# A change to a kernel

A Trainium2 kernel in raw Bass. Each change is traced through the code before it is run; then its result is given, and at the end why.

## The inputs

From the reference program:

~~~python
kernel_name = 'mk_hybrid_d1_jaxref_r8_3297d6'
~~~

The reference program's inputs, by name, type and shape:

~~~text
L0_attn_a_x: float32 [8, 256, 128]
L0_attn_a_W_qkv: float32 [384, 128]
L0_attn_a_b_qkv: float32 [384]
L0_attn_a_W_out: float32 [128, 128]
L0_attn_a_b_out: float32 [128]
L0_attn_b_attention_mask: float32 [4, 128]
L0_attn_b_rel_embeddings: float32 [64, 128]
L0_attn_b_Wq: float32 [128, 128]
L0_attn_b_bq: float32 [128]
L0_attn_b_Wk: float32 [128, 128]
L0_attn_b_bk: float32 [128]
L0_attn_b_Wv: float32 [128, 128]
L0_attn_b_bv: float32 [128]
L0_attn_b_Wo: float32 [128, 128]
L0_attn_b_bo: float32 [128]
L0_attn_b_ln_scale: float32 [128]
L0_attn_b_ln_bias: float32 [128]
L0_ffn_W_base: float32 [128, 128]
L0_ffn_b_base: float32 [128]
L0_ffn_Wd1: float32 [8, 128, 32]
L0_ffn_bd1: float32 [8, 32]
L0_ffn_Wd2: float32 [8, 32, 128]
L0_ffn_bd2: float32 [8, 128]
L0_ffn_Wa_down: float32 [8, 128, 64]
L0_ffn_ba_down: float32 [8, 64]
L0_ffn_Wa_up: float32 [8, 64, 128]
L0_ffn_ba_up: float32 [8, 128]
~~~

## The kernel

This version passes the check below. Parts that the changes do not touch are left out, as marked.

~~~python
from contextlib import ExitStack
import numpy as np
import concourse.bass as bass
from concourse import mybir
from concourse.alu_op_type import AluOpType as ALU
F32 = mybir.dt.float32
BF16 = mybir.dt.bfloat16
ACT = mybir.ActivationFunctionType
AX = mybir.AxisListType
P = 128
D = 128
NH = 16
DH = D // NH
SEQ = 256
NB = 2
# ... lines 16 to 18 left out
NG = NB * 2
NCH = NG * NH // HC
BH = NB * NH
VC = 32
PARTS = 3
KS = PARTS * PARTS * DH
NE, HE, R = 8, 32, 64
SELW = R + D + 1
SPAN, MAX_REL = 32, 64
NIDX = 32
CEN_C, CEN_P = SPAN + SPAN // 2 - 1, SPAN - SPAN // 2 + 1
EPS_LN, EPS_B = 1e-5, 1e-7
SCALE_A = 1.0 / float(np.sqrt(np.float32(DH)))
SCALE_B = 1.0 / float(np.sqrt(np.float32(3 * DH)))
RELW = 2 * SEQ
def relative_buckets():
    rel = np.arange(-(SEQ - 1), SEQ)
    mid = SPAN // 2
    a = np.where((rel < mid) & (rel > -mid), mid - 1, np.abs(rel)).astype(np.float32)
    steps = np.log(a / np.float32(mid)) / np.log(np.float32((MAX_REL - 1) / mid)) * np.float32(mid - 1)
    log_pos = np.ceil(steps.astype(np.float32)) + mid
    return np.where(a <= mid, a, log_pos * np.sign(rel)).astype(np.int32)
def constant_table():
    bucket = dict(zip(range(-(SEQ - 1), SEQ), relative_buckets()))
    order_c = list(range(0, 16)) + list(range(48, 64))
    order_p = list(range(0, 17)) + list(range(49, 64))
    ohc = np.zeros((P, RELW), np.float32)
    ohp = np.zeros((P, RELW), np.float32)
    for r, _ in bucket.items():
        c = int(np.clip(bucket[r] + SPAN, 0, 2 * SPAN - 1))
        p = int(np.clip(-bucket[-r] + SPAN, 0, 2 * SPAN - 1))
        for part in range(PARTS):
            if c != CEN_C:
                ohc[part * NIDX + order_c.index(c), SEQ - 1 - r] = 1.0
            if p != CEN_P:
                ohp[part * NIDX + order_p.index(p), SEQ - 1 + r] = 1.0
    mask = np.zeros((P, NH), np.float32)
    for p in range(P):
        h = p % NH
        mask[p, (h % 4) * 4 + h // 4] = 1.0
    iota = np.broadcast_to(np.arange(NE, dtype=np.float32), (P, NE))
    return np.ascontiguousarray(np.concatenate([np.eye(P, dtype=np.float32), mask, iota, ohc, ohp], axis=1))
C_ID, C_MASK = 0, P
C_IOTA = C_MASK + NH
CW = C_IOTA + NE
class Signal:
    def __init__(self, sem, keys, step=1):
        self.sem, self.step = sem, step
        self.place = {k: n + 1 for n, k in enumerate(keys)}
        assert len(self.place) == len(keys)
    def at(self, key):
        return self.place[key] * self.step
PAIRS = 8 // NB
CHUNKS = [(L, p, i) for L in "ab" for p in range(PAIRS) for i in range(NCH)]
NUMBER = {c: g for g, c in enumerate(CHUNKS)}
POS_BUFS = 3
POS = 8
DJ = 8
def group(n):
    L, p, i = CHUNKS[HC * n]
    m = i // HC
    return (L, p, m // 2, m % 2) if L == "a" else (L, p, m % 2, m // 2)
def front_steps(L, p):
    slots = [[("norm1", L, p)], [], [("norm2", L, p)], [], [("xt", L, p)], [], [("q", L, p)], [("k", L, p)], []]
    if L == "b":
        for n in range(POS + 1):
            slots.append(([("att", p, n)] if n < POS else []) + ([("att_late", p, n - 1)] if n else []))
        slots += [[("v", L, p)], [], []]
    slots += [[("split1", L, p)], [], []]
    if L == "a":
        slots += [[("v", L, p)]]
    return slots + [[("split2", L, p), ("load_qk", L, p)]]
def ffn_steps(s, p):
    slots = [[("norm1", s, p)], [], [], [("norm2", s, p)], [], [("xt", s, p)], [], [("h", s, p, 0)], [("h", s, p, 1)], []]
    slots += [[("rec", s, p, e)] + ([("square", s, p, e - 1)] if e else []) for e in range(NE)]
    slots += [[("square", s, p, NE - 1)], [], [("loss", s, p)]] + [[("pick", s, p, n)] for n in range(4)]
    slots += [[], [], [("act", s, p)], [], [], [("ffo", s, p)]]
    if s == "g":
        slots.append([("store", p)])
    return slots
def inner_steps(p):
    return [[("norm1", "n", p)], [], [("norm2", "n", p), ("inner", p)], []]
BANK_JOBS = ("xt", "q", "k", "att", "v", "h", "rec", "loss", "act", "ffo", "OB", "OT", "OP")
JOB_GAP, ATT_GAP = 1, 2
def make_plan():
    last = PAIRS - 1
    assert PAIRS == 4
    sides = {
        ("a", 0): [(0, front_steps("a", 1))],
        ("a", 1): [(0, front_steps("a", 2)), (16, ffn_steps("f", 0))],
        ("a", 2): [(0, front_steps("a", 3)), (0, ffn_steps("f", 1))],
        ("a", 3): [(0, front_steps("b", 0)), (16, ffn_steps("f", 2))],
        ("b", 0): [(6, front_steps("b", 1)), (0, ffn_steps("f", 3))],
        ("b", 1): [(20, inner_steps(0)), (0, front_steps("b", 2)), (0, ffn_steps("g", 0))],
        ("b", 2): [(20, inner_steps(1)), (0, front_steps("b", 3)), (0, ffn_steps("g", 1))],
        ("b", 3): [(20, inner_steps(2)), (0, ffn_steps("g", 2))],
    }
    plan = [s for slot in front_steps("a", 0) for s in slot] + [("v_copy", "a", 0)]
    due = []
    done = set()
    count = start = last_job = 0
    side = []
    def emit(steps, side):
        nonlocal count, due, last_job
        plan.extend(steps)
        count += 1
        steps_due = [s for when, s in sorted(d for d in due if d[0] <= count)]
        plan.extend(steps_due)
        due = [d for d in due if d[0] > count]
        for s in steps:
            if s[0] == "PV" and s[3] % HC == HC - 1:
                n = NUMBER[s[1:]] // HC
                plan.append(("OM", n))
                due += [(count + 3, ("OB", n)), (count + 6, ("OT", n)), (count + 9, ("OP", n))]
        for step in steps_due:
            if step[0] in BANK_JOBS:
                last_job = count
        if side:
            jobs = [s[0] for s in side[0][1] if s[0] in BANK_JOBS]
            gap = ATT_GAP if jobs == ["att"] else JOB_GAP
            if count - start >= side[0][0] and (not jobs or count - last_job >= gap):
                plan.extend(side.pop(0)[1])
                if jobs:
                    last_job = count
    def weigh(g):
        if g < 0 or g in done:
            return []
        done.add(g)
        nxt = [("v_copy",) + CHUNKS[g + 1][:2]] if g % NCH == NCH - 1 and g + 1 < len(CHUNKS) else []
        return [("PV",) + CHUNKS[g]] + nxt
    turned = set()
    def turn(g):
        if g < 0 or g in turned:
            return []
        turned.add(g)
        return [("T",) + CHUNKS[g]]
    for L in "ab":
        for p in range(PAIRS):
            start = count
            side = [(0, slot) for _, slot in side]
            side += [(first, slot) for first, slots in sides[L, p] for slot in slots]
            for i in range(NCH):
                g = NUMBER[L, p, i]
                if L == "b" and i % (NCH // 2) == 0:
                    jobs = [(p, i * 2 // NCH, c, j) for c in "cp" for j in range(DJ)]
                    for m, key in enumerate(jobs):
                        emit([("D",) + key], side)
                        if m == 1:
                            emit(turn(g - 1), side)
                        if m == 3:
                            emit(weigh(g - 2), side)
                        if m == 6:
                            emit(weigh(g - 1), side)
                emit([("S", L, p, i)], side)
                for steps in (turn(g - 1), weigh(g - 2)):
                    if steps:
                        emit(steps, side)
    emit(turn(len(CHUNKS) - 1), side)
    emit(weigh(len(CHUNKS) - 2), side)
    emit(weigh(len(CHUNKS) - 1), side)
    while due:
        emit([], side)
    for _, slot in side:
        plan.extend(slot)
    for slot in inner_steps(last) + ffn_steps("g", last):
        plan.extend(slot)
    return plan
def build(nc, t):
    with ExitStack() as ctx:
        def sb(name, shape, dt=F32):
            return ctx.enter_context(nc.sbuf_tensor(name, shape, dt))
        def sem(name):
            return ctx.enter_context(nc.semaphore(name))
        cst = sb("cst", [P, CW])
        ident = cst[:, C_ID:C_ID + P]
        iota = cst[:, C_IOTA:C_IOTA + NE]
        oh_c = sb("oh_c", [P, RELW], BF16)
        oh_p = sb("oh_p", [P, RELW], BF16)
        ones = sb("ones", [P, P])
        neg_half = sb("neg_half", [P, NT])
        wq, wk, wv, wo = ({L: sb(f"{n}_{L}", [P, D]) for L in "ab"} for n in ("wq", "wk", "wv", "wo"))
        bq, bk = ({L: sb(f"{n}_{L}", [P, 1]) for L in "ab"} for n in ("bq", "bk"))
        bv, bo = ({L: sb(f"{n}_{L}", [P, D]) for L in "ab"} for n in ("bv", "bo"))
        centre = sb("centre", [P, 2])
        ln_s, ln_b = sb("ln_s", [P, D]), sb("ln_b", [P, D])
        pos_w = {y: sb(f"pos_w_{y}", [P, 4, NIDX, 4]) for y in "cp"}
        w_base = sb("w_base", [P, D])
        wd1 = sb("wd1", [P, NE, HE])
        bd1 = sb("bd1", [P, 2])
        wd2 = sb("wd2", [P, NE // 4, D])
        bd2 = sb("bd2", [P, NE])
        w_all = sb("w_all", [P, NE, SELW])
        x = sb("x", [P, PAIRS, NT, D])
        xn = sb("xn", [P, 2, NT, D])
        xnT = sb("xnT", [P, TOK])
        stats = sb("stats", [P, NT, 6])
        mv = sb("mv", [P, NT, 2])
        ve = sb("ve", [P, NT])
        rstd = sb("rstd", [P, NT])
        parts = sb("parts", [P, PARTS * POS_BUFS * TOK], BF16)
        qk_parts = parts[:, 0:PARTS * 2 * TOK].rearrange("p (s n t) -> p s n t", s=PARTS, n=2)
        att_parts = parts[:].rearrange("p (n s g t) -> p n s g t", n=POS_BUFS, s=PARTS, g=2)
        v = sb("v", [P, NT, NH, VC])
# ... lines 222 to 238 left out
        att = {y: sb(f"att_{y}", [PARTS * NIDX, NB, NH, SEQ], BF16) for y in "cp"}
# ... lines 240 to 384 left out
        m_jobs = [s for s in plan if s[0] in ("xt", "q", "k", "att", "v", "h", "rec", "loss", "act", "ffo", "OB", "OT", "OP")
                  and not (s[0] == "att" and s[2] >= POS)]
# ... lines 387 to 436 left out
        diff_ready = signal("diff_ready", order("rec"))
# ... lines 438 to 472 left out
        def take_m(pe, job):
            n = m_place[job]
            if n >= 2:
# ... lines 476 to 487 left out
                else:
                    read_out = {"xt": xnT_ready, "att": pos_rest_ready, "v": new_v_ready, "h": hidden_ready,
                                "rec": diff_ready, "ffo": ffn_added}[kind]
# ... lines 491 to 511 left out
        with nc.Block() as block:
            @block.sync
            def _(sp):
# ... lines 515 to 545 left out
                def load_positions(p, c, b):
# ... lines 547 to 552 left out
                    sp.dma_start(att["cp"[c]][:, b].rearrange("r h t -> r (h t)"),
# ... lines 554 to 579 left out
            def _(pe):
# ... lines 581 to 598 left out
                def position_terms(p, n):
                    c, b, half = n // 4, n // 2 % 2, n % 2
                    pe.wait_ge(plain_ready.sem, plain_ready.at((p, c)))
                    bank = take_m(pe, ("att", p, n))
# ... lines 603 to 607 left out
                def spread_positions(p, qt, c, j):
                    if j == 0:
                        pe.wait_ge(pos_stack_loaded[c].sem, pos_stack_loaded[c].at((p, NB - 1)))
                    for half in range(2):
                        bank = take_s(pe, ("D", p, qt, c, j, half))[:].rearrange("p (n b) -> p n b", b=BH)
                        for u in range(16 * half, 16 * half + 16):
# ... lines 614 to 621 left out
                            ins = nc.tensor.matmul(
                                bank[:, u % 16, :], table[0:PARTS * NIDX, start:start + P],
                                att[c][:, :, :, fixed:fixed + 1].rearrange("r b h u -> r (b h u)"),
# ... lines 625 to 699 left out
                def reconstruct(s, p, e):
                    pe.wait_ge(hidden_ready.sem, hidden_ready.at((s, p, e // 4)))
                    bank = take_m(pe, ("rec", s, p, e))
# ... lines 703 to 726 left out
                do = {"S": scores, "T": turn_probs, "PV": weigh_values, "D": spread_positions, "OB": turn_back,
                      "OT": turn_out, "OP": project_out, "xt": turn_xn, "v": project_v, "h": hidden,
                      "rec": reconstruct, "loss": sum_losses, "act": adapter_down, "ffo": ffn_out}
                for kind, *key in plan:
                    if kind in ("q", "k"):
                        project(kind, *key)
                    elif kind == "att":
# ... lines 734 to 738 left out
            def _(act):
# ... lines 740 to 747 left out
                def copy_qk(which, L, p):
# ... lines 749 to 752 left out
                    if L == "a":
                        if last:
                            act.wait_ge(rest_ready.sem, rest_ready.at(last + (NB - 1,)))
                        if last_ffn_before[L, p]:
                            act.wait_ge(small_bank_filled.sem, small_bank_filled.at(("rec",) + last_ffn_before[L, p] + (NE - 1,)))
# ... lines 758 to 783 left out
                def position_part1(p, n):
                    bank = small_bank("att", p, n)
                    act.wait_ge(small_bank_filled.sem, small_bank_filled.at(("att", p, n)))
# ... lines 787 to 840 left out
                def hidden(s, p, j):
                    bank = small_bank("h", s, p, j)
                    if j == 0:
                        act.wait_ge(rest_ready.sem, rest_ready.at(last_front_before[s, p] + (NB - 1,)))
                        if last_ffn_before[s, p]:
                            act.wait_ge(small_bank_filled.sem, small_bank_filled.at(("rec",) + last_ffn_before[s, p] + (NE - 1,)))
# ... lines 847 to 865 left out
                for kind, *key in plan:
                    if kind in ("q", "k"):
                        copy_qk(kind, *key)
                    elif kind == "att":
# ... lines 870 to 874 left out
            def _(dve):
# ... lines 876 to 894 left out
                def norm2(s, p):
# ... lines 896 to 905 left out
                    elif s in "fg":
                        if last_front_before[s, p][0] == "b":
                            dve.wait_ge(small_bank_filled.sem, small_bank_filled.at(("att", last_front_before[s, p][1], POS - 1)))
# ... lines 909 to 922 left out
                def take_v(L, p):
# ... lines 924 to 928 left out
                    if L == "b":
                        dve.wait_ge(small_bank_filled.sem, small_bank_filled.at(("att", p, POS // 2 - 1)))
# ... lines 931 to 935 left out
                def position_rest(p, n):
                    bank = small_bank("att", p, n)
# ... lines 938 to 1010 left out
                def difference(s, p, e):
                    bank = small_bank("rec", s, p, e)
                    dve.wait_ge(small_bank_filled.sem, small_bank_filled.at(("rec", s, p, e)))
# ... lines 1014 to 1059 left out
                do = {"S": maxima, "T": move_probs, "D": spread_out, "OB": normalize, "OP": add_out,
                      "norm1": norm1, "norm2": norm2, "inner": inner, "v": take_v, "rec": difference,
                      "loss": choose, "pick": pick, "ffo": add_ffn}
                for kind, *key in plan:
                    if kind == "att":
# ... lines 1065 to 1069 left out
            def _(pool):
# ... lines 1071 to 1086 left out
                def add_centre(which, L, p):
                    if L == "b":
# ... lines 1089 to 1092 left out
                        if last_ffn_before[L, p]:
                            pool.wait_ge(small_bank_filled.sem, small_bank_filled.at(("rec",) + last_ffn_before[L, p] + (NE - 1,)))
# ... lines 1095 to 1149 left out
~~~

## The check

Each version is built for the chip and then run in the instruction-level simulator with its race detector on. The run must end, and the outputs must be finite and agree with the reference within bounds. A version can fail by a data race, a semaphore race, a deadlock, NaN or inf, wrong values, a read of memory that it has not written, or a refusal by the build. The simulator fills memory that was never written with NaN and refuses most reads of bytes that still belong to an earlier tile.

## Change 1, to the kernel above

~~~diff
--- before.py
+++ after.py
@@ -135,7 +135,7 @@
                 last_job = count
         if side:
             jobs = [s[0] for s in side[0][1] if s[0] in BANK_JOBS]
-            gap = ATT_GAP if jobs == ["att"] else JOB_GAP
+            gap = ATT_GAP if jobs == ["att"] or jobs == ["rec"] and L == "b" else JOB_GAP
             if count - start >= side[0][0] and (not jobs or count - last_job >= gap):
                 plan.extend(side.pop(0)[1])
                 if jobs:
~~~

### Trace

1. The diff has one hunk, inside `emit` in `make_plan`. `gap` becomes `ATT_GAP` (2) instead of `JOB_GAP` (1) when the next side slot has `jobs == ["rec"]` and the loop variable `L` is "b". No buffer, bank, shape or semaphore is named. What moves is the place of `("rec", s, p, e)` slots, with the `("square", ...)` riding in them, and of every slot queued behind them in `side`.

2. Parsing. `and` binds tighter than `or`, and the conditional expression is loosest, so the line reads `ATT_GAP if (jobs == ["att"] or (jobs == ["rec"] and L == "b")) else JOB_GAP`. A slot `[("rec", s, p, e), ("square", s, p, e-1)]` gives `jobs == ["rec"]`, because "square" is not in `BANK_JOBS`. That matches all eight rec slots.

3. Is `L` bound inside `emit`? `for L in "ab":` stands in `make_plan` itself, so `L` is a local of the enclosing function and `emit` reads it as a closure cell. `emit` is first called inside that loop, so the cell is filled. After the loop, `emit(turn(len(CHUNKS) - 1), side)` sees "b". `group` has its own `L`, and `emit` assigns no `L`. No NameError arises.

4. Where it acts. During ("b",0) to ("b",3) the sides hold `ffn_steps("f", 3)`, then g 0, g 1, g 2. Each pair gains about one extra emit per rec, about 8 to 10 per FFN. During "a", the FFNs f 0 to f 2 stay as before unless they spill over into "b".

5. Can a pair run out of emits, so that a later front is late? Unpopped slots are kept: `side = [(0, slot) for _, slot in side]`, then the new sides are appended. In pair ("b",0) the list is `front_steps("b", 1)` first, then f 3. `sides` are concatenated in list order, so the front always precedes the FFN of the same pair. However, leftovers of f 3 would precede `inner_steps(0)` and `front_steps("b", 2)` in ("b",1).

6. Count for a "b" pair. Each half pair has 2·DJ = 16 D emits plus turn and weigh, so 32 D emits per pair, plus NCH S emits and their turns and weighs. `HC` is left out; NG = 4, NCH = 64 // HC. `PAIRS` = 4, and `group` maps m = i // HC over 4 values, so NCH = 4·HC, giving HC = 4 and NCH = 16. A pair then has 32 + 16 + about 32 = 80 emits.

7. Slots in ("b",1): inner 4, after a wait of 20 emits; front b: 9 + 9 + 3 + 3 + 1 = 25, with att spaced by 2; FFN: 10 + 8 + 3 + 4 + 6 = 31, plus store for g. The att slots cost about 8 extra. The total is 20 + 4 + 25 + 8 + 32 = 89 before the change, with further delays from OB, OT and OP jobs. So leftovers already exist, and the change adds to them. For ("b",0): 6 + 25 + 8 + 31 = 70, plus 8 gives 78 plus due-job delays.

8. Does the carried tail push `front_steps("b", 3)` past its need? In ("b",2) carried slots come first, perhaps 10 to 25, then 20-start inner, 4, front 33. Front's first slot lands near 24 to 30, its end near 65 of 80. The "rec" slots carried over are at most eight, costing about two emits each. The front must finish before `S, b, 3, 0`; about 15 emits of slack remain, and carried slots that fit within the 20-emit wait cost nothing.

9. Does the dependency order change within side? The list is FIFO: `side.pop(0)`. Relative order of FFN, front and inner steps is unchanged. Only their interleaving with the main D, S, T, PV, OB steps shifts. `inner_steps` needs the OP of the earlier pair; it can only come later, which is safe. `due` steps are independent of `side`.

10. Do the semaphore keys follow? `signal("diff_ready", order("rec"))` takes its order from the plan, and `m_jobs` is built from `plan`; `take_m` uses `m_place[job]` and the kind's reader at n ≥ 2. All engines walk the same `plan`. `last_ffn_before` and `last_front_before` definitions are left out, but FIFO order keeps their relations fixed.

11. Could the new neighbours in the two-bank m sequence deadlock? Each m reuse waits for an earlier job's reader; every engine walks one list, so waits point backwards in plan. The order of OB/OT/OP with rec changes, and such mixtures already occur.

12. At ("b",3) leftovers flush by `for _, slot in side: plan.extend(slot)` before the last inner and g steps, in order; back-to-back rec jobs there rely on `take_m` alone.

13. The forecast is a pass. The riskiest place is a carried-over tail delaying `front_steps("b", 3)`, closed by the slack in step 8; the plan-derived places close the reorder of banks.

Verdict before the run: it passes the check (chance of passing: 84 in 100).

### Result

The version deadlocked.

~~~text
DeadlockException: Deadlock detected!
simulate(): machine quiescent with 9 timeline(s) still parked — deadlock:
  Core 0: SP waits for PL, PL waits for ACT, ACT waits for PE, PE waits for SP.
  Core 0: SP is stuck at I-496 (EventSemaphore, just before kernel.py:521): part3_ready (Sem140) is 14 and must be >= 15. PL I-16750 (TensorTensor, kernel.py:1117) would add 1, but comes 1 instruction after I-16749, where PL is stuck; 1 more instruction would add to it.
  Core 0: PL is stuck at I-16749 (EventSemaphore, just before kernel.py:1117): part2_ready (Sem138) is 14 and must be >= 15. ACT I-12253 (TensorCopy, kernel.py:783) would add 1, but comes 1 instruction after I-12251, where ACT is stuck; 1 more instruction would add to it.
  Core 0: ACT is stuck at I-12251 (TensorCopy, kernel.py:802): score_bank_filled (Sem122) is 416 and must be >= 418. PE I-8247 (Matmult, kernel.py:622) would add 1, but comes 16 instructions after I-8231, where PE is stuck; 95 more instructions would add to it.
  Core 0: PE is stuck at I-8231 (EventSemaphore, just before kernel.py:622): pos_stack_loaded_c (Sem119) is 96 and must be >= 128. SP I-511 (DMACopy, kernel.py:553) would add 16, but comes 11 instructions after I-496, where SP is stuck; 1 more instruction would add to it.
  Core 0: DVE is stuck at I-156
~~~

## Trying a fix

Step 8's slack does not exist. PE wants 128 = 4 pairs x NB x 16 on `pos_stack_loaded_c`: the first D of pair 3. SP must first pass the 15th `part3_ready` (likely of ("b",3)); its part 2 on ACT lies just behind a wait for score banks 417 and 418, that D's two halves. Recounting `emit` with the widened gap, the slots carried into ("b",0) to ("b",2) are 26, 26 and 29. In ("b",2), g 0 ends at emit 42, `inner_steps(1)` at 46, att runs from 58 to 73, v is 75, split1 78, and the two empty slots take 79 and 80. So ("split2", "b", 3) pops one emit late, behind D. The plan has to empty `side` through split2 before a pair starts. Doing so where pairs change covers every pair, preserves FIFO order and keeps the spacing. The DVE line is cut off.

~~~diff
--- before.py
+++ after.py
@@ -156,4 +156,6 @@
         for p in range(PAIRS):
             start = count
+            while any(s[0] == "split2" for _, slot in side for s in slot):
+                plan.extend(side.pop(0)[1])
             side = [(0, slot) for _, slot in side]
             side += [(first, slot) for first, slots in sides[L, p] for slot in slots]
~~~

By the recount only one slot, split2 with load_qk of ("b",3), moves before the first D; all S steps of ("b",2) already precede it, and no bank job is involved. Earlier pairs finish split2 at emits 75 and 77, so the loop is idle there. FFN g 1 then starts whole in ("b",3), and g 2 spills a short tail. The remaining risk is a left-out wait that the later g steps upset; it looks small. Chance of passing: 88 in 100.

The patched version passed the check.

The run bears out the order of events and that moving split2 of ("b", 3) ahead of the pair's first D cures the deadlock; the patched version was not run on a chip. The counts of carried slots were not printed by the run. By the recount only one slot moves, and the rec spacing stays. A longer backlog would be emptied without its gaps. That ACT's wait belongs to the first D's two halves rests on left-out lines, and so does the reading that the 15th `part3_ready` is of ("b", 3) and comes from the split steps.

## Why change 1 failed

The rule comes from the code: PE, ACT and DVE are printed walking one `plan` in order. A step may wait for work placed later in it only if that work can be done without this step and without anything held behind it on any engine. No printed assertion guards that order. Before the change, a gap of `JOB_GAP` between rec slots let the front finish in time. A chip would likely hang too: the Trainium skill's hang page names unsatisfiable semaphore waits as a usual cause.

The trace in hindsight. Step 8 asked the right question and closed it on a guess: "perhaps 10 to 25" carried slots and a front ending "near 65 of 80". Step 7 had fed it "6 + 25 + 8 + 31 = 70" for ("b",0), with nothing carried in, and step 4 left "unless they spill over" untested. Step 5 likewise put `front_steps("b", 1)` at the head of the list in ("b",0), where the tail of f 2 stands. Step 8 also named the wrong deadline: `S, b, 3, 0` comes after sixteen D emits, and it was the first D step that waited.

The printed code settles the spill without a full simulation. An "a" pair after the first has 48 emits: 16 S, 16 turns, 16 weighs. ("a", 3) queues `front_steps("b", 0)`, 25 slots with at least 7 more emits between the eight att jobs, and then 31 slots of f 2. That is 63, so at least 15 slots enter ("b", 0). There 15 + 25 + 7 + 31 = 78 of 80 emits are used before any hold by the twelve due OB, OT and OP jobs and before the new rec gaps. The backlog then rolls through ("b", 1) into ("b", 2).

Step 11's "waits point backwards in plan" does not follow from every engine walking one list. It may fit the m banks it spoke of, but for the wait on `pos_stack_loaded` it held only if the front ended in time. Step 13 repeated that slack. The 80 emits, HC = 4 and the parsing in step 2 were right.

To carry over. When a change slows a FIFO of side steps in a static plan, carry the backlog from the first pair through every later one, and compare the last slot of each front with the first step that waits on it.
